# A change to a kernel

A Trainium2 kernel in raw Bass. Each change is traced through the code before it is run; then its result is given, and at the end why.

## The inputs

From the reference program:

~~~python
kernel_name = 'mk_flamingo_gated_d2_seqx_r8_7550d1'
~~~

The reference program's inputs, by name, type and shape:

~~~text
x: float32 [32, 100, 256]
ctx_512: float32 [32, 1444, 64]
g_xattn: float32 [2]
g_ffn: float32 [2]
L0_xattn_Wq: float32 [256, 256]
L0_xattn_Wkv_expand: float32 [512, 64]
L0_xattn_Wout: float32 [256, 256]
L0_ffn_router_w: float32 [8, 256]
L0_ffn_w_gate: float32 [8, 176, 256]
L0_ffn_w_up: float32 [8, 176, 256]
L0_ffn_w_down: float32 [8, 256, 176]
L1_xattn_Wq: float32 [2048, 256]
L1_xattn_w_kc_q: float32 [16, 128, 192]
L1_xattn_w_kc_kv: float32 [16, 128, 64]
L1_xattn_W_qr: float32 [16, 192, 64]
L1_xattn_W_kr: float32 [16, 64, 64]
L1_xattn_Wo: float32 [256, 2048]
L1_ffn_w1: float32 [1024, 256]
L1_ffn_b1: float32 [1024]
L1_ffn_gamma: float32 [1024]
L1_ffn_beta: float32 [1024]
L1_ffn_w2: float32 [256, 1024]
L1_ffn_b2: float32 [256]
~~~

## The kernel

This version passes the check below. Parts that the changes do not touch are left out, as marked.

~~~python
from contextlib import ExitStack
import concourse.bass as bass
from concourse import mybir
F32 = mybir.dt.float32
F32R = mybir.dt.float32r
BF16 = mybir.dt.bfloat16
U32 = mybir.dt.uint32
ALU = mybir.AluOpType
ACT = mybir.ActivationFunctionType
AX = mybir.AxisListType
B, S, D = 32, 100, 256
LK, DL = 1444, 64
G = 4
NG = B // G
T = G * S
KT = D // 128
H = 16
HD = D // H
E, I = 8, 176
IT = E * I // 128
HK, CQ, R = 128, 192, 64
HALF = CQ // 2
NT = 12
KP = 121
CH = 2
CQS = H * S // CH
QT = [128] * 6 + [32]
F = 1024
EPS = 1e-5
PRIMED = 1
ROUND = 12582912.0
def keys_of(r):
    return KP if r < 4 else KP - 1
# ... lines 34 to 42 left out
def phase_load(nc, ctx, sem, io, m):
    loaded, gates = sem("inputs_loaded"), sem("gates_ready")
    with nc.Block() as block:
# ... lines 46 to 55 left out
        def _(a):
            a.wait_ge(loaded, 16 * 7)
            a.activation(m.tg[:], m.gates[:], ACT.Tanh).then_inc(gates, 1)
        @block.vector
        def _(v):
# ... lines 61 to 67 stand in the diff
    with ExitStack() as ctx:
        sb = lambda n, s, d=F32: ctx.enter_context(nc.sbuf_tensor(n, s, d))
        ps = lambda n, s, d=F32: ctx.enter_context(nc.psum_tensor(n, s, d))
        def count(name):
            counters.append(sem(name))
            return counters[-1]
# ... lines 74 to 77 left out
        wo = sb("a_wo", [128, KT, D])
# ... lines 79 to 84 stand in the diff
        xn = sb("a_xn", [S, G, D])
        xt = [sb(f"a_xt{i}", [128, KT, T], F32R) for i in range(2)]
        latt = [sb(f"a_latt{i}", [DL, T], F32R) for i in range(2)]
        qt = sb("a_qt", [128, KT, T])
        kt = sb("a_kt", [128, KT, T])
# ... lines 90 to 93 left out
        prob = sb("a_prob", [S, NQ, 4, S])
        pt = sb("a_pt", [S, 2, 4, S])
        rden = sb("a_rden", [S, H])
        cn = sb("a_cn", [S, D])
        ct = sb("a_ct", [128, KT, S])
        s_ps = ps("a_s_ps", [128, 4, 512])
        p_ps = ps("a_p_ps", [128, 2, 512])
        o_ps = ps("a_o_ps", [128, 512])
        f_ps = ps("a_f_ps", [128, 512])
        w_loaded, w_ready = sem("a_w_loaded"), count("a_w_ready")
        ln, rstd_ready, xn_ready = count("a_ln"), count("a_rstd_ready"), count("a_xn_ready")
        dense_mm, dense_out = count("a_dense_mm"), count("a_dense_out")
        kbd_ready, split_hi, latg_ready = count("a_kbd_ready"), count("a_split_hi"), count("a_latg_ready")
        s_ready, max_ready, diff_ready = count("a_s_ready"), count("a_max_ready"), count("a_diff_ready")
        prob_ready, pt_ready, pt_copied, pv_done = count("a_prob_ready"), count("a_pt_ready"), count("a_pt_copied"), count("a_pv_done")
# ... lines 109 to 115 stand in the diff
            def _(sp):
                for c in counters:
                    sp.sem_inc(c, PRIMED)
# ... lines 119 to 136 left out
            def _(v):
                v.wait_ge(w_loaded, 16 * NLOAD)
                for raw, w in ((wq_raw, wq), (wk_raw, wk), (wv_raw, wv)):
                    v.tensor_copy(w[0][:], raw[:]).then_inc(w_ready, 1)
                v.wait_ge(w_ready, PRIMED + 3)
                for raw, w in ((wq_raw, wq), (wk_raw, wk), (wv_raw, wv)):
                    v.tensor_tensor(w[1][:], raw[:], w[0][:].bitcast(F32), ALU.subtract).then_inc(w_ready, 1)
# ... lines 144 to 149 stand in the diff
                    xg = lambda j: m.x[:, bass.ds((it * G + j) * D, D)]
                    layernorm_stats(v, xg, stats, mv, ve, G, ln, it * (2 * G + 1), m.carrier)
                    v.wait_ge(rstd_ready, PRIMED + it + 1)
                    for j in range(G):
                        v.tensor_scalar(xn[:, j, :], xg(j), mv[:, j, 0:1], rstd[:, j:j + 1],
                                        ALU.subtract, ALU.mult).then_inc(xn_ready, 1)
                    for n in range(ND):
                        v.wait_ge(dense_mm, PRIMED + it * ND + n + 1)
                        src = p_ps[:, n % 2, 0:T]
# ... lines 159 to 231 left out
            def _(pe):
                pe.wait_ge(w_ready, PRIMED + NW)
                with pe.Fori(0, NG) as it:
# ... lines 235 to 265 left out
                    for n in range(2):
                        out_of(7 + n)
                        for j in range(2):
                            cols = slice((2 * n + j) * S, (2 * n + j + 1) * S)
                            for i, (w, x) in enumerate(((0, 0), (0, 1), (1, 0))):
                                mm = pe.matmul(p_ps[0:S, (7 + n) % 2, j * D:(j + 1) * D], latt[x][:, cols], wv[w][:],
                                               start=(i == 0), stop=(i == 2))
                        mm.then_inc(dense_mm, 1)
                    def scores(b, q):
                        n = it * G * NQ + b * NQ + q
# ... lines 276 to 282 stand in the diff
                        mm.then_inc(s_ready, 1)
                    pe.wait_ge(dense_out, PRIMED + (it + 1) * ND)
                    for q in range(NQ):
                        scores(0, q)
# ... lines 287 to 319 left out
def phase_moe(nc, outer, sem, io, m):
    counters = []
    with ExitStack() as ctx:
        sb = lambda n, s, d=F32: ctx.enter_context(nc.sbuf_tensor(n, s, d))
        ps = lambda n, s, d=F32: ctx.enter_context(nc.psum_tensor(n, s, d))
        def count(name):
            counters.append(sem(name))
            return counters[-1]
# ... lines 328 to 337 left out
        stats, mv, ve, rstd = sb("b_stats", [S, G, 6]), sb("b_mv", [S, G, 2]), sb("b_ve", [S, G]), sb("b_rstd", [S, G])
        xn = sb("b_xn", [S, G, D])
        xt = [sb(f"b_xt{i}", [128, KT, T], F32R) for i in range(2)]
# ... lines 341 to 351 left out
        w_loaded, w_ready, raw_split = sem("b_w_loaded"), count("b_w_ready"), count("b_raw_split")
        ln, rstd_ready, xn_ready = count("b_ln"), count("b_rstd_ready"), count("b_xn_ready")
# ... lines 354 to 358 left out
        x_added = count("b_x_added")
        NW = 8
# ... lines 361 to 527 left out
def phase_l1_weights(nc, outer, sem, io, m):
    with ExitStack() as ctx:
        sb = lambda n, s, d=F32: ctx.enter_context(nc.sbuf_tensor(n, s, d))
        ps = lambda n, s, d=F32: ctx.enter_context(nc.psum_tensor(n, s, d))
# ... lines 532 to 538 left out
        m_mm, m_out, c_mm, c_out = sem("w_m_mm"), sem("w_m_out"), sem("w_c_mm"), sem("w_c_out")
        with nc.Block() as block:
# ... lines 541 to 571 left out
            def _(v):
                for h in range(H):
                    v.wait_ge(a_mm, h + 1)
                    src = a_ps[:, h % 4, 0:KT * CQ].rearrange("p (k q) -> p k q", k=KT)
                    v.tensor_copy(m.a[0][:, :, h, :], src).then_inc(a_hi, 1)
                    v.wait_ge(a_hi, h + 1)
                    v.tensor_tensor(m.a[1][:, :, h, :], src, m.a[0][:, :, h, :].bitcast(F32), ALU.subtract).then_inc(a_out, 1)
            @block.scalar
            def _(a):
# ... lines 581 to 597 stand in the diff
            counters.append(sem(name))
            return counters[-1]
# ... lines 600 to 638 stand in the diff
                for c in counters:
                    sp.sem_inc(c, PRIMED)
                sp.dma_start(qcos[:], io["qcos"]).then_inc(t_loaded, 16)
                sp.dma_start(qsin[:], io["qsin"]).then_inc(t_loaded, 16)
                sp.dma_start(kcos[:], io["kcos"]).then_inc(t_loaded, 16)
                sp.dma_start(ksin[:], io["ksin"]).then_inc(t_loaded, 16)
                with sp.Fori(0, B) as b:
                    sp.wait_ge(kva_ready, PRIMED + b * 2)
                    src = io["ctx_512"][bass.ds(b, 1)].rearrange("b l d -> (b l) d")
# ... lines 648 to 650 left out
                    sp.dma_start(kv[120:121, 4:NT, :], src[1432:1440].unsqueeze(0)).then_inc(kv_loaded, 16)
                sp.wait_ge(kv_loaded, B * 48)
                sp.wait_ge(t_loaded, 16 * 4)
            @block.gpsimd
# ... lines 655 to 705 stand in the diff
                        v.tensor_scalar(xn[:, j, :], xg(j), mv[:, j, 0:1], rstd[:, j:j + 1],
                                        ALU.subtract, ALU.mult).then_inc(xn_ready, 1)
                    for k in range(KT):
                        v.wait_ge(xt_ps_ready, PRIMED + it * KT + k + 1)
                        v.tensor_copy(xt[0][:, k, :], m_ps[:, k, 0:T]).then_inc(split_hi, 1)
# ... lines 711 to 782 stand in the diff
                        for j in range(G):
# ... lines 784 to 893 stand in the diff
    with ExitStack() as ctx:
        sb = lambda n, s, d=F32: ctx.enter_context(nc.sbuf_tensor(n, s, d))
        ps = lambda n, s, d=F32: ctx.enter_context(nc.psum_tensor(n, s, d))
        def count(name):
            counters.append(sem(name))
            return counters[-1]
        w1r, w2r = sb("d_w1r", [128, KT, F]), sb("d_w2r", [128, FT, D])
# ... lines 901 to 906 stand in the diff
        xmax, xinv, xscale, xdeq = (sb(f"d_x{n}", [S, G]) for n in ("max", "inv", "scale", "deq"))
        xq = sb("d_xq", [S, G, D], BF16)
        xqt = sb("d_xqt", [128, KT, T], BF16)
# ... lines 910 to 913 left out
        hq = sb("d_hq", [S, G, F], BF16)
# ... lines 915 to 917 left out
        t_ps = ps("d_t_ps", [128, 2, 1024], BF16)
        y_ps = ps("d_y_ps", [128, 2, 512])
        loaded, w_ready, w_sum = sem("d_loaded"), count("d_w_ready"), count("d_w_sum")
        vec, rstd_ready, hrstd_ready = count("d_vec"), count("d_rstd_ready"), count("d_hrstd_ready")
# ... lines 922 to 925 left out
        y_ready, x_added, stored, res_ready = count("d_y_ready"), count("d_x_added"), sem("d_stored"), count("d_res_ready")
        NPRE = 16
        NV = 17 + 11 * G
        with nc.Block() as block:
# ... lines 930 to 958 left out
            def _(v):
                v.wait_ge(loaded, 16 * 6)
                n = [0]
                def pre(ins):
                    ins.then_inc(w_ready, 1)
                    n[0] += 1
                    v.wait_ge(w_ready, PRIMED + n[0])
# ... lines 966 to 970 left out
                pre(v.reciprocal(wscale[:], wmean[:]))
                pre(v.tensor_scalar(wmean[:], wmean[:], 1.0 / 127.0, None, ALU.mult))
                for i, (r_, w) in enumerate(((w1r, w1), (w2r, w2))):
                    pre(v.tensor_scalar(r_[:], r_[:], wscale[:, i:i + 1], ROUND, ALU.mult, ALU.add))
# ... lines 975 to 981 stand in the diff
                with v.Fori(0, NG) as it:
                    xg = lambda j: m.x[:, bass.ds((it * G + j) * D, D)]
                    layernorm_stats(v, xg, stats, mv, ve, G, vec, it * NV, m.carrier)
# ... lines 985 to 1061 left out
            def _(pe):
                pe.wait_ge(w_ready, PRIMED + 3)
                pe.matmul(h_ps[:, 0, 0:2], ones[:], wabs[:], start=True, stop=True).then_inc(w_sum, 1)
                pe.wait_ge(w_ready, PRIMED + NPRE)
                with pe.Fori(0, NG) as it:
# ... lines 1067 to 1073 stand in the diff
                        if j >= 2:
                            pe.wait_ge(h1_ready, PRIMED + it * G + j - 1)
# ... lines 1076 to 1080 left out
                    for j in range(G):
                        nb = it * G + j
                        pe.wait_ge(hq_ready, PRIMED + nb + 1)
# ... lines 1084 to 1090 stand in the diff
                            mm = pe.matmul(y_ps[0:S, j // 2, (j % 2) * D:(j % 2 + 1) * D], hqt[:, j % 2, f, :], w2[:, f, :],
# ... lines 1092 to 1096 left out
def build(nc, io):
    with ExitStack() as outer:
        sb = lambda n, s, d=F32: outer.enter_context(nc.sbuf_tensor(n, s, d))
# ... lines 1100 to 1106 stand in the diff
        phase_load(nc, outer, sem, io, m)
# ... lines 1108 to 1111 left out
        if STOP >= 3:
# ... lines 1113 to 1119 stand in the diff
        if STOP >= 4:
# ... lines 1121 to 1158 left out
def kernel(**inputs):
# ... lines 1160 to 1182 left out
    for n, v in lay.items():
        arrays[f"in_{n}"] = v
        io[n] = nc.dram_tensor(f"in_{n}", v.shape, F32, kind="ExternalInput").ap()
    io["out"] = nc.dram_tensor("out_rows", (B, S, D), F32, kind="ExternalOutput").ap()
# ... lines 1187 to 1189 left out
~~~

## The check

Each version is built for the chip and then run in the instruction-level simulator with its race detector on. The run must end, and the outputs must be finite and agree with the reference within bounds. A version can fail by a data race, a semaphore race, a deadlock, NaN or inf, wrong values, a read of memory that it has not written, or a refusal by the build. The simulator fills memory that was never written with NaN and refuses most reads of bytes that still belong to an earlier tile.

## Change 1, to the kernel above

~~~diff
--- before.py
+++ after.py
@@ -61,7 +61,6 @@
             v.memset(m.mhalf[:], -0.5).then_inc(gates, 1)
             v.wait_ge(loaded, 16 * 7)
             v.tensor_copy(m.identr[:], m.ident[:]).then_inc(gates, 1)
-            v.tensor_copy(m.identb[:], m.ident[:]).then_inc(gates, 1)
 def phase_l0_attention(nc, outer, sem, io, m):
     NQ = 4
     counters = []
@@ -79,6 +78,7 @@
         lat = sb("a_lat", [S, B * DL])
         mask_raw = sb("a_mask_raw", [S, S])
         mask = sb("a_mask", [S, 4, S], BF16)
+        identb = sb("a_identb", [128, 128], BF16)
         headsel_raw, headsel = sb("a_headsel_raw", [128, 8]), sb("a_headsel", [128, 8, S])
         latg = sb("a_latg", [S, G + 1, DL])
         stats, mv, ve, rstd = sb("a_stats", [S, G, 6]), sb("a_mv", [S, G, 2]), sb("a_ve", [S, G]), sb("a_rstd", [S, G])
@@ -109,7 +109,7 @@
         rden_ready, cn_ready, ct_ready, ct_copied = count("a_rden_ready"), count("a_cn_ready"), count("a_ct_ready"), count("a_ct_copied")
         f_ready, x_added = count("a_f_ready"), count("a_x_added")
         NLOAD = 7
-        NW = 10
+        NW = 11
         ND = 9
         with nc.Block() as block:
             @block.sync
@@ -144,6 +144,7 @@
                 v.tensor_copy(mask[:], mask_raw[:].unsqueeze(1).broadcast_to((S, 4, S))).then_inc(w_ready, 1)
                 v.memset(va[:, :, :, HD], 1.0).then_inc(w_ready, 1)
                 v.memset(latg[:, G, :], 0.0).then_inc(w_ready, 1)
+                v.tensor_copy(identb[:], m.ident[:]).then_inc(w_ready, 1)
                 v.tensor_copy(headsel[:], headsel_raw[:].unsqueeze(2).broadcast_to((128, 8, S))).then_inc(w_ready, 1)
                 v.wait_ge(w_ready, PRIMED + NW)
                 with v.Fori(0, NG) as it:
@@ -276,7 +277,7 @@
                         pe.wait_ge(kbd_ready, PRIMED + it * G + b + 1)
                         pe.wait_ge(diff_ready, PRIMED + n - NQ + 1 if b > 0 else it * G * NQ)
                         o = s_ps[0:S, q, 0:4 * S]
-                        pe.matmul(o, m.identb[0:S, 0:S], mask[:].rearrange("p h k -> p (h k)"), start=True, stop=False)
+                        pe.matmul(o, identb[0:S, 0:S], mask[:].rearrange("p h k -> p (h k)"), start=True, stop=False)
                         mm = pe.matmul(o, qt[:, q // 2, b * S:(b + 1) * S],
                                        kbd[b % 2][:, q // 2, 4 * (q % 2):4 * (q % 2) + 4, :].rearrange("p h k -> p (h k)"),
                                        start=False, stop=True)
@@ -581,17 +582,15 @@
                 for h in range(H):
                     a.wait_ge(m_mm, h + 1)
                     src = b_ps[0:HALF, h % 2, 0:2 * DL].rearrange("p (i d) -> p i d", i=2)
-                    for i in range(2):
-                        ins = a.activation(m.mqk[:, :, h, i * DL:(i + 1) * DL], src, ACT.Copy)
-                    ins.then_inc(m_out, 1)
+                    a.activation(m.mqk[:, :, h, :], src, ACT.Copy).then_inc(m_out, 1)
                 for hh in range(H // 2):
                     a.wait_ge(c_mm, hh + 1)
                     a.activation(m.cvo[:, hh, :], b_ps[:, 2 + hh % 2, 0:D], ACT.Copy).then_inc(c_out, 1)
 def phase_l1_attention(nc, outer, sem, io, m):
-    NCH = B * CH
     NQT = len(QT)
-    counters = []
+    HEADS = [2 * i for i in range(H // 2)] + [2 * i + 1 for i in range(H // 2)]
     with ExitStack() as ctx:
+        counters = []
         sb = lambda n, s, d=F32: ctx.enter_context(nc.sbuf_tensor(n, s, d))
         ps = lambda n, s, d=F32: ctx.enter_context(nc.psum_tensor(n, s, d))
         def count(name):
@@ -600,39 +599,61 @@
         qcos, qsin = sb("c_qcos", [HALF, 2, S]), sb("c_qsin", [HALF, 2, S])
         kcos, ksin = sb("c_kcos", [KP, NT, DL]), sb("c_ksin", [KP, NT, DL])
         stats, mv, ve, rstd = sb("c_stats", [S, G, 6]), sb("c_mv", [S, G, 2]), sb("c_ve", [S, G]), sb("c_rstd", [S, G])
-        xn = sb("c_xn", [S, G, D])
         xt = [sb(f"c_xt{i}", [128, KT, T], F32R) for i in range(2)]
-        rot = sb("c_rot", [HALF, 2, 2, T])
-        qg = sb("c_qg", [128, G, CH * CQS])
-        q1 = sb("c_q1", [128, CH * CQS], F32R)
-        q2 = sb("c_q2", [65, CH * CQS], F32R)
+        q1 = sb("c_q1", [128, G, CH * CQS], F32R)
+        q2 = sb("c_q2", [65, G, CH * CQS], F32R)
         kv = sb("c_kv", [KP, NT, DL])
-        ks = sb("c_ks", [KP, NT, DL])
-        kva = sb("c_kva", [KP, NT, DL + 1])
-        k1 = sb("c_k1", [128, NT * KP], F32R)
-        k2 = sb("c_k2", [65, NT * KP], F32R)
+        kva = [sb(f"c_kva{i}", [KP, NT, DL + 1]) for i in range(2)]
+        k1 = [sb(f"c_k1{i}", [128, NT * KP], F32R) for i in range(2)]
+        k2 = [sb(f"c_k2{i}", [65, NT * KP], F32R) for i in range(2)]
         mneg = sb("c_mneg", [128, NQT, 65], F32R)
-        prob = sb("c_prob", [KP, 3, CQS])
+        prob = sb("c_prob", [KP, 2, CQS])
         rc, rs = (prob[0:HALF, i, :].rearrange("p (i n) -> p i n", i=2) for i in range(2))
+        late = sb("c_late", [128, NQT * CH * DL + CQS])
+        xn = late[0:S, 0:G * D].rearrange("p (b d) -> p b d", b=G)
+        rot = late[0:HALF, 0:4 * T].rearrange("p (a i n) -> p a i n", a=2, i=2)
+        cn = late[:, 0:NQT * CH * DL].rearrange("p (t c d) -> p t c d", t=NQT, c=CH)
+        ct = late[:, NQT * CH * DL:]
         rden = sb("c_rden", [128, NQT])
-        cn = sb("c_cn", [128, NQT, CH, DL])
-        ct = sb("c_ct", [128, CQS])
         s_ps = ps("c_s_ps", [128, 2, 2, 512])
         m_ps = ps("c_m_ps", [128, 3, 512])
         o_ps = ps("c_o_ps", [128, 512])
+        m_flat = m_ps[:, :, :].rearrange("p a n -> p (a n)")
         t_loaded, consts = sem("c_t_loaded"), count("c_consts")
         ln, rstd_ready, xn_ready = count("c_ln"), count("c_rstd_ready"), count("c_xn_ready")
         xt_ps_ready, split_hi, xt_ready = count("c_xt_ps_ready"), count("c_split_hi"), count("c_xt_ready")
         wide_ready, roped, rot_ready = count("c_wide_ready"), count("c_roped"), count("c_rot_ready")
-        qg_ps_ready, qg_ready = count("c_qg_ps_ready"), count("c_qg_ready")
+        q_ps_ready, q1_ready, q2_ready = count("c_q_ps_ready"), count("c_q1_ready"), count("c_q2_ready")
         kv_loaded, kv_roped, kva_ready = sem("c_kv_loaded"), count("c_kv_roped"), count("c_kva_ready")
         kt_ready, k1_hi, k1_ready, k2_ready = count("c_kt_ready"), count("c_k1_hi"), count("c_k1_ready"), count("c_k2_ready")
-        q1_ready, q2_ready = count("c_q1_ready"), count("c_q2_ready")
         maxs_ready, mneg_ready, row_ready, row_copied = count("c_maxs_ready"), count("c_mneg_ready"), count("c_row_ready"), count("c_row_copied")
         s_ready, prob_ready, pv_done = count("c_s_ready"), count("c_prob_ready"), count("c_pv_done")
         rden_ready, cn_ready, ct_ps_ready, ct_ready = count("c_rden_ready"), count("c_cn_ready"), count("c_ct_ps_ready"), count("c_ct_ready")
         f_ready, x_added = count("c_f_ready"), count("c_x_added")
         parts = ((0, 0), (0, 1), (1, 0))
+        def beside_head(i):
+            if i == 3:
+                return [("keys", 0)]
+            if i >= 11:
+                return [("max", 0, 0, t) for t in range(NQT) if t * 5 // NQT == i - 11] + ([("row", 0, 0)] if i == 15 else [])
+            return []
+        def beside_tile(j, c, r):
+            todo = []
+            if c == 0:
+                if j > 0 and r in (1, 2):
+                    todo.append(("turn", j - 1) if r == 1 else ("project", j - 1))
+                if 3 <= r < 3 + NQT:
+                    todo.append(("max", j, 1, r - 3))
+                if r == 11:
+                    todo.append(("row", j, 1))
+            elif j + 1 < G:
+                if r == 1:
+                    todo.append(("keys", j + 1))
+                if 3 <= r < 3 + NQT:
+                    todo.append(("max", j + 1, 0, r - 3))
+                if r == 11:
+                    todo.append(("row", j + 1, 0))
+            return todo
         with nc.Block() as block:
             @block.sync
             def _(sp):
@@ -655,51 +676,89 @@
             def _(g):
                 g.wait_ge(t_loaded, 16 * 4)
                 with g.Fori(0, NG) as it:
-                    g.wait_ge(ln, PRIMED + (it + 1) * (2 * G + 1))
-                    g.tensor_tensor(rstd[:], ve[:], m.mhalf[0:S, 0:G], ALU.pow).then_inc(rstd_ready, 1)
-                    for h in range(H):
-                        n = it * H + h
-                        g.wait_ge(roped, PRIMED + 2 * (n + 1))
-                        if h >= 2:
-                            g.wait_ge(qg_ps_ready, PRIMED + n - 1)
-                        for i in range(2):
-                            ins = g.tensor_tensor(rot[:, h % 2, i, :], rc[:, i, :], rs[:, 1 - i, :], ALU.add)
-                        ins.then_inc(rot_ready, 1)
-                    with g.Fori(0, G) as j:
+                    def rotate_keys(j):
                         b = it * G + j
                         g.wait_ge(kv_loaded, (b + 1) * 48)
-                        g.tensor_tensor(ks[:], kv[:], ksin[:], ALU.mult).then_inc(kv_roped, 1)
-                        g.tensor_tensor(kv[:], kv[:], kcos[:], ALU.mult).then_inc(kv_roped, 1)
-                        g.wait_ge(kv_roped, PRIMED + (b + 1) * 2)
-                        g.wait_ge(pv_done, PRIMED + b * CH * NT)
+                        if j >= 2:
+                            g.wait_ge(pv_done, PRIMED + (b - 1) * CH * NT)
+                        else:
+                            g.wait_ge(pv_done, PRIMED + it * G * CH * NT)
+                        g.tensor_tensor(kva[j % 2][:, :, 0:DL], kv[:], kcos[:], ALU.mult).then_inc(kv_roped, 1)
+                        g.wait_ge(kv_roped, PRIMED + 2 * b + 1)
+                        g.tensor_tensor(kv[:], kv[:], ksin[:], ALU.mult).then_inc(kv_roped, 1)
+                        g.wait_ge(kv_roped, PRIMED + 2 * b + 2)
                         for i in range(2):
                             c0 = slice(i * DL // 2, (i + 1) * DL // 2)
                             c1 = slice((1 - i) * DL // 2, (2 - i) * DL // 2)
-                            g.tensor_tensor(kva[:, :, c0], kv[:, :, c0], ks[:, :, c1], ALU.add).then_inc(kva_ready, 1)
-                        g.wait_ge(k1_hi, PRIMED + (b + 1) * 3)
+                            g.tensor_tensor(kva[j % 2][:, :, c0], kva[j % 2][:, :, c0], kv[:, :, c1], ALU.add).then_inc(kva_ready, 1)
+                    def copy_keys(j):
+                        g.wait_ge(k1_hi, PRIMED + (it * G + j + 1) * 3)
                         g.sem_inc(m.carrier, 1)
-                        g.tensor_copy(k2[0:DL, :], k1[0:DL, :]).then_inc(k2_ready, 1)
-            def normalise(v, b, c):
-                ch = b * CH + c
-                v.wait_ge(pv_done, PRIMED + (ch + 1) * NT)
-                o = o_ps[:, 0:NQT * (DL + 1)].rearrange("p (t d) -> p t d", t=NQT)
-                last = QT[-1]
-                v.reciprocal(rden[:, 0:NQT - 1], o[:, 0:NQT - 1, DL]).then_inc(rden_ready, 1)
-                v.reciprocal(rden[0:last, NQT - 1:NQT], o[0:last, NQT - 1, DL:DL + 1]).then_inc(rden_ready, 1)
-                v.wait_ge(rden_ready, PRIMED + (ch + 1) * 2)
-                v.tensor_tensor(cn[:, 0:NQT - 1, c, :], o[:, 0:NQT - 1, 0:DL],
-                                rden[:, 0:NQT - 1].unsqueeze(2).broadcast_to((128, NQT - 1, DL)), ALU.mult).then_inc(cn_ready, 1)
-                v.tensor_scalar(cn[0:last, NQT - 1, c, :], o[0:last, NQT - 1, 0:DL], rden[0:last, NQT - 1:NQT], None,
-                                ALU.mult).then_inc(cn_ready, 1)
+                        g.tensor_copy(k2[j % 2][0:DL, :], k1[j % 2][0:DL, :]).then_inc(k2_ready, 1)
+                    g.wait_ge(ln, PRIMED + (it + 1) * (2 * G + 1))
+                    g.tensor_tensor(rstd[:], ve[:], m.mhalf[0:S, 0:G], ALU.pow).then_inc(rstd_ready, 1)
+                    rotate_keys(0)
+                    for i in range(H):
+                        n = it * H + i
+                        g.wait_ge(roped, PRIMED + 2 * (n + 1))
+                        if i >= 2:
+                            g.wait_ge(q_ps_ready, PRIMED + n - 1)
+                        for a in range(2):
+                            ins = g.tensor_tensor(rot[:, i % 2, a, :], rc[:, a, :], rs[:, 1 - a, :], ALU.add)
+                        ins.then_inc(rot_ready, 1)
+                        if i == 5:
+                            copy_keys(0)
+                    for j in range(1, G):
+                        rotate_keys(j)
+                        copy_keys(j)
             @block.vector
             def _(v):
                 v.wait_ge(t_loaded, 16 * 4)
-                v.memset(kva[:, :, DL], 1.0).then_inc(consts, 1)
-                v.memset(k2[DL:DL + 1, :].bitcast(F32), 1.0).then_inc(consts, 1)
+                for i in range(2):
+                    v.memset(kva[i][:, :, DL], 1.0).then_inc(consts, 1)
+                    v.memset(k2[i][DL:DL + 1, :].bitcast(F32), 1.0).then_inc(consts, 1)
                 v.memset(mneg[:].bitcast(F32), 0.0).then_inc(consts, 1)
-                v.wait_ge(consts, PRIMED + 3)
+                v.wait_ge(consts, PRIMED + 5)
                 with v.Fori(0, NG) as it:
                     xg = lambda j: m.x[:, bass.ds((it * G + j) * D, D)]
+                    def split_keys(j):
+                        b = it * G + j
+                        for k in range(3):
+                            cols = slice(k * 4 * KP, (k + 1) * 4 * KP)
+                            v.wait_ge(kt_ready, PRIMED + b * 3 + k + 1)
+                            v.tensor_copy(k1[j % 2][0:DL, cols], m_ps[0:DL, k, 0:4 * KP]).then_inc(k1_hi, 1)
+                            v.wait_ge(k1_hi, PRIMED + b * 3 + k + 1)
+                            v.tensor_tensor(k1[j % 2][DL:128, cols], m_ps[0:DL, k, 0:4 * KP], k1[j % 2][0:DL, cols].bitcast(F32),
+                                            ALU.subtract).then_inc(k1_ready, 1)
+                    def reduce_max(j, c, t):
+                        ch, n = (it * G + j) * CH + c, QT[t]
+                        v.wait_ge(maxs_ready, PRIMED + ch * NQT + t + 1)
+                        v.tensor_reduce(mneg[0:n, t, DL:DL + 1], m_ps[0:n, :, 0:4 * KP], AX.XY, ALU.max, negate=True).then_inc(mneg_ready, 1)
+                    def copy_row(j, c):
+                        ch = (it * G + j) * CH + c
+                        v.wait_ge(row_ready, PRIMED + ch + 1)
+                        v.tensor_copy(q2[DL:DL + 1, j, c * CQS:(c + 1) * CQS], m_flat[DL:DL + 1, 0:CQS]).then_inc(row_copied, 1)
+                    def normalise(j, c):
+                        ch = (it * G + j) * CH + c
+                        v.wait_ge(pv_done, PRIMED + (ch + 1) * NT)
+                        o = o_ps[:, 0:NQT * (DL + 1)].rearrange("p (t d) -> p t d", t=NQT)
+                        last = QT[-1]
+                        v.reciprocal(rden[:, 0:NQT - 1], o[:, 0:NQT - 1, DL]).then_inc(rden_ready, 1)
+                        v.reciprocal(rden[0:last, NQT - 1:NQT], o[0:last, NQT - 1, DL:DL + 1]).then_inc(rden_ready, 1)
+                        v.wait_ge(rden_ready, PRIMED + (ch + 1) * 2)
+                        if c == 0 and j > 0:
+                            v.wait_ge(ct_ps_ready, PRIMED + it * G + j)
+                        v.tensor_tensor(cn[:, 0:NQT - 1, c, :], o[:, 0:NQT - 1, 0:DL],
+                                        rden[:, 0:NQT - 1].unsqueeze(2).broadcast_to((128, NQT - 1, DL)), ALU.mult).then_inc(cn_ready, 1)
+                        v.tensor_scalar(cn[0:last, NQT - 1, c, :], o[0:last, NQT - 1, 0:DL], rden[0:last, NQT - 1:NQT], None,
+                                        ALU.mult).then_inc(cn_ready, 1)
+                    def add_x(j):
+                        v.wait_ge(f_ready, PRIMED + it * G + j + 1)
+                        v.scalar_tensor_tensor(xg(j), m_ps[0:S, 2, 0:D], m.tg[0:S, 1:2], xg(j), ALU.mult, ALU.add).then_inc(x_added, 1)
+                    def beside(todo):
+                        for what, *at in todo:
+                            if what in ("keys", "max", "row", "project"):
+                                {"keys": split_keys, "max": reduce_max, "row": copy_row, "project": add_x}[what](*at)
                     layernorm_stats(v, xg, stats, mv, ve, G, ln, it * (2 * G + 1), m.carrier)
                     v.wait_ge(rstd_ready, PRIMED + it + 1)
                     for j in range(G):
@@ -711,72 +770,65 @@
                         v.wait_ge(split_hi, PRIMED + it * KT + k + 1)
                         v.tensor_tensor(xt[1][:, k, :], m_ps[:, k, 0:T], xt[0][:, k, :].bitcast(F32), ALU.subtract).then_inc(xt_ready, 1)
                     table = lambda a: a[:].unsqueeze(2).broadcast_to((HALF, 2, G, S))
-                    for h in range(H):
-                        n = it * H + h
+                    def low_queries(i):
+                        n, h = it * H + i, HEADS[i]
+                        cols = slice((h % 2) * CQS + (h // 2) * S, (h % 2) * CQS + (h // 2 + 1) * S)
+                        v.wait_ge(q1_ready, PRIMED + 2 * n + 1)
+                        v.tensor_tensor(q2[0:DL, :, cols], o_ps[0:DL, 0:T].rearrange("p (b s) -> p b s", b=G),
+                                        q1[0:DL, :, cols].bitcast(F32), ALU.subtract).then_inc(q2_ready, 1)
+                    for i in range(H):
+                        n = it * H + i
                         v.wait_ge(wide_ready, PRIMED + n + 1)
-                        if h >= 1:
+                        if i >= 1:
                             v.wait_ge(rot_ready, PRIMED + n)
-                        src = s_ps[0:HALF, h % 2, :, 0:T].rearrange("p i (b s) -> p i b s", b=G)
+                        src = s_ps[0:HALF, i % 2, :, 0:T].rearrange("p i (b s) -> p i b s", b=G)
                         v.tensor_tensor(rc.rearrange("p i (b s) -> p i b s", b=G), src, table(qcos), ALU.mult).then_inc(roped, 1)
                         v.tensor_tensor(rs.rearrange("p i (b s) -> p i b s", b=G), src, table(qsin), ALU.mult).then_inc(roped, 1)
-                    v.wait_ge(qg_ready, PRIMED + (it + 1) * H)
-                    v.sem_inc(m.carrier, 1)
-                    with v.Fori(0, G) as j:
-                        b = it * G + j
-                        qj = qg[:, bass.ds(j, 1), :].rearrange("p a n -> p (a n)")
-                        v.tensor_copy(q1[:], qj).then_inc(q1_ready, 1)
-                        v.wait_ge(q1_ready, PRIMED + b + 1)
-                        v.tensor_tensor(q2[0:DL, :], qg[0:DL, bass.ds(j, 1), :].rearrange("p a n -> p (a n)"),
-                                        q1[0:DL, :].bitcast(F32), ALU.subtract).then_inc(q2_ready, 1)
-                        for k in range(3):
-                            cols = slice(k * 4 * KP, (k + 1) * 4 * KP)
-                            v.wait_ge(kt_ready, PRIMED + b * 3 + k + 1)
-                            v.tensor_copy(k1[0:DL, cols], m_ps[0:DL, k, 0:4 * KP]).then_inc(k1_hi, 1)
-                            v.wait_ge(k1_hi, PRIMED + b * 3 + k + 1)
-                            v.tensor_tensor(k1[DL:128, cols], m_ps[0:DL, k, 0:4 * KP], k1[0:DL, cols].bitcast(F32),
-                                            ALU.subtract).then_inc(k1_ready, 1)
+                        if i >= 2:
+                            low_queries(i - 2)
+                        beside(beside_head(i))
+                    low_queries(H - 2)
+                    low_queries(H - 1)
+                    for j in range(G):
                         for c in range(CH):
-                            ch = b * CH + c
-                            for t, n in enumerate(QT):
-                                v.wait_ge(maxs_ready, PRIMED + ch * NQT + t + 1)
-                                v.tensor_reduce(mneg[0:n, t, DL:DL + 1], m_ps[0:n, :, 0:4 * KP], AX.XY, ALU.max,
-                                                negate=True).then_inc(mneg_ready, 1)
-                            v.wait_ge(row_ready, PRIMED + ch + 1)
-                            v.tensor_copy(q2[DL:DL + 1, c * CQS:(c + 1) * CQS],
-                                          m_ps[DL:DL + 1, :, :].rearrange("p a n -> p (a n)")[:, 0:CQS]).then_inc(row_copied, 1)
-                            if c == 1:
-                                normalise(v, b, 0)
-                        normalise(v, b, 1)
-                        v.wait_ge(f_ready, PRIMED + b + 1)
-                        xs = m.x[:, bass.ds(b * D, D)]
-                        v.scalar_tensor_tensor(xs, o_ps[0:S, 0:D], m.tg[0:S, 1:2], xs, ALU.mult, ALU.add).then_inc(x_added, 1)
+                            for r in range(NT):
+                                if r == 0 and (j, c) != (0, 0):
+                                    normalise(j if c else j - 1, 1 - c)
+                                beside(beside_tile(j, c, r))
+                    normalise(G - 1, 1)
+                    add_x(G - 1)
                     v.wait_ge(x_added, PRIMED + (it + 1) * G)
-            def qps(h):
-                return m_ps[:, 2, 0:T] if h % 2 == 0 else o_ps[:, 0:T]
             @block.scalar
             def _(a):
                 with a.Fori(0, NG) as it:
-                    for h in range(H):
-                        a.wait_ge(qg_ps_ready, PRIMED + it * H + h + 1)
-                        c, hh = h % 2, h // 2
-                        dst = qg[:, :, c * CQS + hh * S:c * CQS + (hh + 1) * S]
-                        a.activation(dst, qps(h).rearrange("p (b s) -> p b s", b=G), ACT.Copy).then_inc(qg_ready, 1)
-                    with a.Fori(0, G) as j:
+                    for i in range(H):
+                        n, h = it * H + i, HEADS[i]
+                        cols = slice((h % 2) * CQS + (h // 2) * S, (h % 2) * CQS + (h // 2 + 1) * S)
+                        a.wait_ge(q_ps_ready, PRIMED + n + 1)
+                        for half in range(2):
+                            a.activation(q1[half * DL:(half + 1) * DL, :, cols], o_ps[0:DL, 0:T].rearrange("p (b s) -> p b s", b=G),
+                                         ACT.Copy).then_inc(q1_ready, 1)
+                    for j in range(G):
                         b = it * G + j
+                        def copy_turned(jj):
+                            a.wait_ge(ct_ps_ready, PRIMED + it * G + jj + 1)
+                            a.activation(ct, m_flat[:, 0:CQS], ACT.Copy).then_inc(ct_ready, 1)
                         for c in range(CH):
                             for r in range(NT):
                                 n = (b * CH + c) * NT + r
                                 a.wait_ge(s_ready, PRIMED + n + 1)
-                                if c * NT + r >= 3:
-                                    a.wait_ge(pv_done, PRIMED + n - 2)
+                                if (j * CH + c) * NT + r >= 2:
+                                    a.wait_ge(pv_done, PRIMED + n - 1)
                                 k = keys_of(r)
-                                a.activation(prob[0:k, r % 3, :].rearrange("p (i n) -> p i n", i=2),
+                                a.activation(prob[0:k, r % 2, :].rearrange("p (i n) -> p i n", i=2),
                                              s_ps[0:k, r % 2, :, 0:CQS // 2], ACT.Exp).then_inc(prob_ready, 1)
-                        a.wait_ge(ct_ps_ready, PRIMED + b + 1)
-                        a.activation(ct[:], m_ps[:, :, :].rearrange("p a n -> p (a n)")[:, 0:CQS], ACT.Copy).then_inc(ct_ready, 1)
+                                for what, *at in beside_tile(j, c, r):
+                                    if what == "turn":
+                                        copy_turned(*at)
+                    copy_turned(G - 1)
             @block.tensor
             def _(pe):
-                pe.wait_ge(consts, PRIMED + 3)
+                pe.wait_ge(consts, PRIMED + 5)
                 with pe.Fori(0, NG) as it:
                     pe.wait_ge(xn_ready, PRIMED + (it + 1) * G)
                     for k in range(KT):
@@ -784,110 +836,112 @@
                             mm = pe.transpose(m_ps[:, k, j * S:(j + 1) * S], xn[:, j, k * 128:(k + 1) * 128], m.ident[0:S, 0:S])
                         mm.then_inc(xt_ps_ready, 1)
                     pe.wait_ge(xt_ready, PRIMED + (it + 1) * KT)
-                    def wide(h):
-                        if h >= 2:
-                            pe.wait_ge(roped, PRIMED + 2 * (it * H + h - 1))
-                        for i in range(2):
+                    def wide(i):
+                        if i >= 2:
+                            pe.wait_ge(roped, PRIMED + 2 * (it * H + i - 1))
+                        for a in range(2):
                             for p, (w, x) in enumerate(parts):
                                 for k in range(KT):
-                                    mm = pe.matmul(s_ps[0:HALF, h % 2, i, 0:T], m.a[w][:, k, h, i * HALF:(i + 1) * HALF], xt[x][:, k, :],
+                                    mm = pe.matmul(s_ps[0:HALF, i % 2, a, 0:T], m.a[w][:, k, HEADS[i], a * HALF:(a + 1) * HALF], xt[x][:, k, :],
                                                    start=(p == 0 and k == 0), stop=(p == 2 and k == KT - 1))
                         mm.then_inc(wide_ready, 1)
-                    def absorbed(h):
-                        n = it * H + h
+                    def absorbed(i):
+                        n = it * H + i
                         pe.wait_ge(rot_ready, PRIMED + n + 1)
-                        if h >= 2:
-                            pe.wait_ge(qg_ready, PRIMED + n - 1)
-                        for i in range(2):
-                            mm = pe.matmul(qps(h), m.mqk[:, i, h, :], rot[:, h % 2, i, :], start=(i == 0), stop=(i == 1))
-                        mm.then_inc(qg_ps_ready, 1)
-                    wide(0)
-                    wide(1)
-                    for h in range(2, H):
-                        wide(h)
-                        absorbed(h - 2)
-                    absorbed(H - 2)
-                    absorbed(H - 1)
-                    with pe.Fori(0, G) as j:
+                        if i >= 1:
+                            pe.wait_ge(q2_ready, PRIMED + n)
+                            pe.wait_ge(q1_ready, PRIMED + 2 * n)
+                        for a in range(2):
+                            mm = pe.matmul(o_ps[0:DL, 0:T], m.mqk[:, a, HEADS[i], :], rot[:, i % 2, a, :], start=(a == 0), stop=(a == 1))
+                        mm.then_inc(q_ps_ready, 1)
+                    def turn_keys(j):
                         b = it * G + j
                         pe.wait_ge(kva_ready, PRIMED + (b + 1) * 2)
-                        pe.wait_ge(qg_ready, PRIMED + (it + 1) * H)
                         pe.sem_inc(m.carrier, 1)
                         for k in range(3):
                             for r in range(4 * k, 4 * k + 4):
-                                mm = pe.transpose(m_ps[0:DL, k, (r - 4 * k) * KP:(r - 4 * k + 1) * KP],
-                                                  kva[:, r, 0:DL], m.ident[0:KP, 0:KP])
+                                mm = pe.transpose(m_ps[0:DL, k, (r - 4 * k) * KP:(r - 4 * k + 1) * KP], kva[j % 2][:, r, 0:DL], m.ident[0:KP, 0:KP])
                             mm.then_inc(kt_ready, 1)
-                        pe.wait_ge(k1_ready, PRIMED + (b + 1) * 3)
-                        pe.wait_ge(q1_ready, PRIMED + b + 1)
-                        def maxima(c, t):
-                            ch = b * CH + c
-                            if t > 0:
-                                pe.wait_ge(mneg_ready, PRIMED + ch * NQT + t)
-                            n = QT[t]
-                            for k in range(3):
-                                mm = pe.matmul(m_ps[0:n, k, 0:4 * KP], q1[:, c * CQS + t * 128:c * CQS + t * 128 + n],
-                                               k1[:, k * 4 * KP:(k + 1) * 4 * KP], start=True, stop=True)
-                            mm.then_inc(maxs_ready, 1)
-                        def maxima_row(c):
-                            ch = b * CH + c
-                            pe.wait_ge(mneg_ready, PRIMED + (ch + 1) * NQT)
-                            for t, n in enumerate(QT):
-                                mm = pe.matmul(m_ps[0:DL + 1, t // 4, (t % 4) * 128:(t % 4) * 128 + n], mneg[0:n, t, :],
-                                               m.identr[0:n, 0:n], start=True, stop=True)
-                            mm.then_inc(row_ready, 1)
-                        def scores(c, r):
-                            n = (b * CH + c) * NT + r
-                            k = keys_of(r)
-                            if c * NT + r >= 2:
-                                pe.wait_ge(prob_ready, PRIMED + n - 1)
-                            for i in range(2):
-                                cols = slice(c * CQS + i * CQS // 2, c * CQS + (i + 1) * CQS // 2)
-                                o = s_ps[0:k, r % 2, i, 0:CQS // 2]
-                                pe.matmul(o, k1[:, r * KP:r * KP + k], q1[:, cols], start=True, stop=False)
-                                mm = pe.matmul(o, k2[:, r * KP:r * KP + k], q2[:, cols], start=False, stop=True)
-                            mm.then_inc(s_ready, 1)
-                        def values(c, r):
-                            n = (b * CH + c) * NT + r
-                            pe.wait_ge(prob_ready, PRIMED + n + 1)
-                            if r == 0:
-                                pe.wait_ge(cn_ready, PRIMED + (b * CH + c) * 2)
-                                if c == 0:
-                                    pe.wait_ge(x_added, PRIMED + b)
-                            k = keys_of(r)
-                            for t, w in enumerate(QT):
-                                mm = pe.matmul(o_ps[0:w, t * (DL + 1):(t + 1) * (DL + 1)], prob[0:k, r % 3, t * 128:t * 128 + w],
-                                               kva[0:k, r, :], start=(r == 0 and t == 0), stop=(r == NT - 1), skip_group_check=True)
-                            mm.then_inc(pv_done, 1)
-                        for t in range(NQT):
-                            maxima(0, t)
-                        maxima_row(0)
-                        pe.wait_ge(k2_ready, PRIMED + b + 1)
-                        pe.wait_ge(q2_ready, PRIMED + b + 1)
-                        pe.wait_ge(row_copied, PRIMED + b * CH + 1)
-                        for r in range(NT):
-                            scores(0, r)
-                            if 1 <= r < 1 + NQT:
-                                maxima(1, r - 1)
-                            if r == 9:
-                                maxima_row(1)
-                            if r > 0:
-                                values(0, r - 1)
-                        pe.wait_ge(row_copied, PRIMED + b * CH + 2)
-                        scores(1, 0)
-                        values(0, NT - 1)
-                        for r in range(1, NT):
-                            scores(1, r)
-                            values(1, r - 1)
-                        values(1, NT - 1)
-                        pe.wait_ge(cn_ready, PRIMED + (b + 1) * CH * 2)
+                    def maxima(j, c, t):
+                        ch, n = (it * G + j) * CH + c, QT[t]
+                        if t > 0:
+                            pe.wait_ge(mneg_ready, PRIMED + ch * NQT + t)
+                        elif c == 0:
+                            pe.wait_ge(k1_ready, PRIMED + (it * G + j + 1) * 3)
+                            pe.wait_ge(q1_ready, PRIMED + 2 * (it * H + (H // 2 if j == 0 else H)))
+                        elif j > 0:
+                            pe.wait_ge(x_added, PRIMED + it * G + j)
+                        else:
+                            pe.wait_ge(q1_ready, PRIMED + 2 * (it + 1) * H)
+                        for k in range(3):
+                            mm = pe.matmul(m_ps[0:n, k, 0:4 * KP], q1[:, j, c * CQS + t * 128:c * CQS + t * 128 + n],
+                                           k1[j % 2][:, k * 4 * KP:(k + 1) * 4 * KP], start=True, stop=True)
+                        mm.then_inc(maxs_ready, 1)
+                    def maxima_row(j, c):
+                        ch = (it * G + j) * CH + c
+                        pe.wait_ge(mneg_ready, PRIMED + (ch + 1) * NQT)
+                        for t, n in enumerate(QT):
+                            mm = pe.matmul(m_ps[0:DL + 1, t // 4, (t % 4) * 128:(t % 4) * 128 + n], mneg[0:n, t, :],
+                                           m.identr[0:n, 0:n], start=True, stop=True)
+                        mm.then_inc(row_ready, 1)
+                    def turn_outputs(j):
+                        pe.wait_ge(cn_ready, PRIMED + (it * G + j + 1) * CH * 2)
+                        pe.wait_ge(row_copied, PRIMED + (it * G + j) * CH + (3 if j + 1 < G else 2))
                         for t, w in enumerate(QT):
                             mm = pe.transpose(m_ps[:, t // 4, (t % 4) * 128:(t % 4) * 128 + w], cn[0:w, t, :, :], m.ident[0:w, 0:w])
                         mm.then_inc(ct_ps_ready, 1)
-                        pe.wait_ge(ct_ready, PRIMED + b + 1)
+                    def project(j):
+                        pe.wait_ge(ct_ready, PRIMED + it * G + j + 1)
                         for hh in range(H // 2):
-                            mm = pe.matmul(o_ps[0:S, 0:D], ct[:, hh * S:(hh + 1) * S], m.cvo[:, hh, :], start=(hh == 0), stop=(hh == H // 2 - 1))
+                            mm = pe.matmul(m_ps[0:S, 2, 0:D], ct[:, hh * S:(hh + 1) * S], m.cvo[:, hh, :], start=(hh == 0), stop=(hh == H // 2 - 1))
                         mm.then_inc(f_ready, 1)
+                    def beside(todo):
+                        for what, *at in todo:
+                            {"keys": turn_keys, "max": maxima, "row": maxima_row, "turn": turn_outputs, "project": project}[what](*at)
+                    def scores(j, c, r):
+                        n = ((it * G + j) * CH + c) * NT + r
+                        k = keys_of(r)
+                        if (j * CH + c) * NT + r >= 2:
+                            pe.wait_ge(prob_ready, PRIMED + n - 1)
+                        if r == 0:
+                            pe.wait_ge(row_copied, PRIMED + (it * G + j) * CH + c + 1)
+                            pe.wait_ge(k2_ready, PRIMED + it * G + j + 1)
+                        for i in range(2):
+                            cols = slice(c * CQS + i * CQS // 2, c * CQS + (i + 1) * CQS // 2)
+                            o = s_ps[0:k, r % 2, i, 0:CQS // 2]
+                            pe.matmul(o, k1[j % 2][:, r * KP:r * KP + k], q1[:, j, cols], start=True, stop=False)
+                            mm = pe.matmul(o, k2[j % 2][:, r * KP:r * KP + k], q2[:, j, cols], start=False, stop=True)
+                        mm.then_inc(s_ready, 1)
+                    def values(j, c, r):
+                        n = ((it * G + j) * CH + c) * NT + r
+                        pe.wait_ge(prob_ready, PRIMED + n + 1)
+                        if r == 0 and (j, c) != (0, 0):
+                            pe.wait_ge(cn_ready, PRIMED + ((it * G + j) * CH + c) * 2)
+                        k = keys_of(r)
+                        for t, w in enumerate(QT):
+                            mm = pe.matmul(o_ps[0:w, t * (DL + 1):(t + 1) * (DL + 1)], prob[0:k, r % 2, t * 128:t * 128 + w],
+                                           kva[j % 2][0:k, r, :], start=(r == 0 and t == 0), stop=(r == NT - 1), skip_group_check=True)
+                        mm.then_inc(pv_done, 1)
+                    for i in range(H):
+                        wide(i)
+                        if i >= 2:
+                            absorbed(i - 2)
+                        beside(beside_head(i))
+                    absorbed(H - 2)
+                    absorbed(H - 1)
+                    pe.wait_ge(q2_ready, PRIMED + (it + 1) * H)
+                    before = None
+                    for j in range(G):
+                        for c in range(CH):
+                            for r in range(NT):
+                                scores(j, c, r)
+                                beside(beside_tile(j, c, r))
+                                if before:
+                                    values(*before)
+                                before = (j, c, r)
+                    values(*before)
+                    turn_outputs(G - 1)
+                    project(G - 1)
 def phase_l1_ffn(nc, outer, sem, io, m):
     FT = F // 128
     counters = []
@@ -901,6 +955,7 @@
         w1, w2 = sb("d_w1", [128, KT, F], BF16), sb("d_w2", [128, FT, D], BF16)
         b1, gamma, beta, b2 = sb("d_b1", [S, F]), sb("d_gamma", [S, F]), sb("d_beta", [S, F]), sb("d_b2", [S, D])
         ones = sb("d_ones", [128, 128])
+        identb = sb("d_identb", [128, 128], BF16)
         wabs, wmean, wscale = sb("d_wabs", [128, 2]), sb("d_wmean", [128, 2]), sb("d_wscale", [128, 2])
         stats, mv, ve, rstd = sb("d_stats", [S, G, 6]), sb("d_mv", [S, G, 2]), sb("d_ve", [S, G]), sb("d_rstd", [S, G])
         xn = sb("d_xn", [S, G, D])
@@ -975,7 +1030,7 @@
                     pre(v.tensor_scalar(r_[:], r_[:], -ROUND, 1.0, ALU.add, ALU.min))
                     pre(v.tensor_scalar(w[:], r_[:], -1.0, None, ALU.max))
                 pre(v.tensor_scalar(b2[:], b2[:], m.tg[0:S, 3:4], None, ALU.mult))
-                pre(v.memset(xmax[:], 0.0))
+                pre(v.tensor_copy(identb[:], m.ident[:]))
                 pre(v.memset(hmax[:], 0.0))
                 pre(v.memset(xinv[:], 0.0))
                 assert n[0] == NPRE
@@ -1067,7 +1122,7 @@
                     pe.wait_ge(vec, PRIMED + it * NV + 2 * G + 1 + G + 5 + 3)
                     for k in range(KT):
                         for j in range(G):
-                            mm = pe.transpose(t_ps[:, 0, (k * G + j) * S:(k * G + j + 1) * S], xq[:, j, k * 128:(k + 1) * 128], m.identb[0:S, 0:S])
+                            mm = pe.transpose(t_ps[:, 0, (k * G + j) * S:(k * G + j + 1) * S], xq[:, j, k * 128:(k + 1) * 128], identb[0:S, 0:S])
                     mm.then_inc(xt_ps_ready, 1)
                     pe.wait_ge(xt_ready, PRIMED + it + 1)
                     for j in range(G):
@@ -1084,7 +1139,7 @@
                         if j == 0:
                             pe.wait_ge(x_added, PRIMED + it * G)
                         for f in range(FT):
-                            mm = pe.transpose(t_ps[:, 1, f * S:(f + 1) * S], hq[:, j, f * 128:(f + 1) * 128], m.identb[0:S, 0:S])
+                            mm = pe.transpose(t_ps[:, 1, f * S:(f + 1) * S], hq[:, j, f * 128:(f + 1) * 128], identb[0:S, 0:S])
                         mm.then_inc(ht_ps_ready, 1)
                         pe.wait_ge(ht_ready, PRIMED + nb + 1)
                         for f in range(FT):
@@ -1100,7 +1155,7 @@
         sem = lambda n: outer.enter_context(nc.semaphore(n))
         m = Shared()
         m.x = sb("x_rows", [S, B * D])
-        m.ident, m.identr, m.identb = sb("ident", [128, 128]), sb("identr", [128, 128], F32R), sb("identb", [128, 128], BF16)
+        m.ident, m.identr = sb("ident", [128, 128]), sb("identr", [128, 128], F32R)
         m.gates, m.tg = sb("gates", [128, 4]), sb("tanh_gates", [128, 4])
         m.mhalf = sb("minus_half", [128, G])
         m.carrier = sem("wait_carrier")
@@ -1113,7 +1168,7 @@
             with ExitStack() as l1:
                 sl = lambda n, s, d=F32: l1.enter_context(nc.sbuf_tensor(n, s, d))
                 m.a = [sl(f"l1_a{i}", [128, KT, H, CQ], F32R) for i in range(2)]
-                m.mqk = sl("l1_mqk", [HALF, 2, H, 2 * DL])
+                m.mqk = sl("l1_mqk", [HALF, 2, H, DL])
                 m.cvo = sl("l1_cvo", [128, H // 2, D])
                 phase_l1_weights(nc, outer, sem, io, m)
                 phase_l1_attention(nc, outer, sem, io, m)
~~~

### Trace

1. The hunks, in order.
 - Load: the `m.identb` copy and its `gates` increment go.
 - L0: `a_identb` is added, `NW` goes 10 to 11, one copy increments `w_ready`, and `scores` reads `identb`.
 - L1 weights: `m.mqk` shrinks from `2 * DL` to `DL` with one write.
 - L1 attention declarations: `q1`, `q2` for all G batches; `kva`, `k1`, `k2` doubled; `prob` has 2 slots; `late` overlays `xn`, `rot`, `cn`, `ct`; `m_flat`; new semaphores `q_ps_ready`, `q1_ready`, `q2_ready`.
 - GpSimd: key rotation in `kva`/`kv`.
 - Vector, Scalar, Tensor: the head loop uses only `o_ps` for queries, and the key, maximum and output steps are interleaved through `beside_head` and `beside_tile`.
 - FFN: `d_identb` replaces the `xmax` memset; two transposes read it.
 - Build: `m.identb` is gone, `m.mqk` is smaller.

2. Load, L0, FFN. `a_identb` is written before `v.wait_ge(w_ready, PRIMED + NW)`, and PE waits for the same 11, so the read is covered. FFN keeps `NPRE = 16`, because one `pre` replaces another. Whether `xmax` is fully written before its first read, and whether some other line waits on `gates`, lies in left-out lines; the printed ones show neither as a fault.

3. Space in L1 attention, bytes per partition.
 - Outer: 32768 + 512 + 512 + 48 = 33840. Weights: `m.a` 49152, `mqk` 8192, `cvo` 8192. Subtotal 99376.
 - Tables 1600 + 6144, statistics 160, `xt` 6400, `q1` and `q2` 51200, `kv` 3072, `kva` 6240, `k1` and `k2` 23232, `mneg` 1820, `prob` 6400, `late` 6784, `rden` 28: 113080.
 - Total 212456. The Trainium skill's SBUF page gives 224 - 16, about 208 KiB usable, about 212,800. The margin is about 350 bytes. Rounding each tensor to 32 adds about 184 and still fits. PSUM is 4 + 3 + 1 = 8 banks.

4. Head loop, progress. At PE step i: `wide(i)` needs `roped` through head i-2, then `absorbed(i-2)` needs `rot` i-2 and `q2_ready` through i-3. Vector step i ropes i, then runs `low_queries(i-2)`. For i=2: `absorbed(0)` waits only for rot 0; the low part of head 0 follows at Vector step 2; `absorbed(1)` at PE step 3 waits for it. For i=15, `absorbed(13)` needs low 12, done at Vector step 14. GpSimd at i waits `PRIMED + n - 1`, that is `absorbed` through i-2, the last reader of that `rot` slot. No cycle.

5. Keys in the head loop. `rotate_keys(0)` precedes the heads on GpSimd, so PE step 3 finds `kva_ready`; Vector step 3 splits the keys; GpSimd's `copy_keys(0)` at i=5 waits for those three `k1_hi`. `m_ps` was last read for `xt`, closed by `xt_ready`. At step 11 the first maximum waits `q1_ready` of 2 * 8: `HEADS` puts the even heads first, and these fill exactly chunk 0. `t * 5 // 7` places t = 0,1 / 2 / 3,4 / 5 / 6 at steps 11 to 15, and the row at 15; both engines use the same list.

6. `o_ps` between Scalar and Vector. Is the bank shared unsafely? `low_queries` waits `PRIMED + 2 * n + 1`, the first of two Scalar copies, so the second Scalar copy can read `o_ps` while Vector reads it. No bytes are written, so values cannot differ by order. The Trainium skill's PSUM page nevertheless says ScalarE-read with VectorE-read in one bank and quadrant raises a collision on hardware. Whether the simulator's detector counts two reads is not settled by the code. The next write is closed: `absorbed` waits both `q2_ready` of n and `q1_ready` of 2n. This suspicion stays open as a read-read overlap.

7. The first `values` after the heads: PE waits all `q2_ready`, but does the last Scalar copy of head 15 still read `o_ps`? `values` waits `prob_ready`, whose Exp comes after that copy in Scalar's queue, which the skill calls strict FIFO. Closed.

8. Overlays in `late`. `rot` covers floats 0 to 1600, over `xn` (0 to 1024), `cn` (0 to 896) and `ct` (896 to 1696). `rot` is first written after `roped`, hence after `wide`, `xt_ready` and the `xn` transposes. `cn` is first written after `pv_done`, which PE reaches after every `absorbed`. On the next trip `xn` follows `add_x(G - 1)`, whose `f_ready` follows every read of `cn` and `ct`. `rc`/`rs` in `prob` are read by GpSimd before `absorbed(15)`, and Exp 0 follows. Each closes.

9. Tile loop, middle trip, j=1. At (1,0,0) PE issues scores, then `values(0,1,11)`; Vector's `normalise(0,1)` can finish. At (1,0,1) `turn_outputs(0)` waits `cn_ready` of 4 and `row_copied` of 3, supplied by the row for (1,0) at (0,1,11). Scalar copies `ct` after Exp (1,0,1); PE projects into bank 2 at r=2 after `ct_ready`; Vector adds; the maximum for (1,1,0) waits `x_added` of 1. `m_ps` is handed on in order. At (1,1,0) `scores` waits the row, so `turn_keys(2)` at r=1 overwrites a read row.
 Its `kva[0]` needs `pv_done` of 24, batch 0, met at (1,0,0). `normalise(1,0)` waits `ct_ps_ready` of 1 before it overwrites `cn`.

10. `prob` with two slots: Exp n waits `pv_done` of n-1, so tile n-2 is consumed; PE reaches `values(n-2)` in step n-1. `k1[(j+1)%2]` is split after `normalise(j, 0)`, so batch j-1 has no scores left; its `k2` copy precedes those scores through `k2_ready`. `kv` is reloaded only after both additions, at `kva_ready` of 2b, and `kv_roped` of 2b+1 separates the cosine read from the in-place sine write. Last trip: `turn_outputs(3)` uses `row_copied` + 2, all rows that exist, and `copy_turned(G - 1)` matches it. No cycle, no stale slot.

11. Values: `q1` carries the rounded query in both halves, `k1` high and low keys, `q2` the remainder and the negated maximum, `k2` high keys and ones; the product is the former one. `mqk` without its duplicate matches the two Scalar copies.

12. Weighing: the riskiest new accesses are the `o_ps` overlap of step 6, two reads with every write held back, and the margin of about 350 bytes. A flag on read against read would be the likeliest failure; nothing else printed stays open. The forecast is a pass.

Verdict before the run: it passes the check (chance of passing: 71 in 100).

### Result

The version failed with a data race.

~~~text
PsumBankConflict: PSUM bank conflict (core 0): DVE READ(c_o_ps) and the earlier Activation READ(c_o_ps) both use PSUM bank 7, partitions 0-31, and nothing orders them: the earlier instruction is Activation instruction #411 and engine DVE is only synchronized with Activation instructions through #410.
Prior Instruction I-3176 : ACT Activation out=[dt.float32r@c_q1_set+409600:[[6400, 64], [1600, 4], [1, 100]]] in=[dt.float32@c_o_ps_set:[[512, 64], [1, 400]], 0, 1, 0] func=ActivationFunctionType.Copy  update:S[c_q1_ready]++1
Current Instruction I-2488 : DVE TensorTensor wait:S[c_q1_ready]>=R[DVE_tmp_2485] out=[dt.float32r@c_q2_set:[[6400, 64], [1600, 4], [1, 100]]] in=[dt.float32@c_o_ps_set:[[512, 64], [1, 400]], dt.float32@c_q1_set:[[6400, 64], [1600, 4], [1, 100]]] op=AluOpType.subtract  update:S[c_q2_ready]++1
~~~

## Trying a fix

Step 6 found this overlap and left it open. Activation #411 is the second Scalar copy of a head; DVE is synchronized only through #410, the first, and both read `c_o_ps` in bank 7. The Vector wait in `low_queries` has to count both copies.

~~~diff
--- before.py
+++ after.py
@@ -774,5 +774,5 @@
                         n, h = it * H + i, HEADS[i]
                         cols = slice((h % 2) * CQS + (h // 2) * S, (h % 2) * CQS + (h // 2 + 1) * S)
-                        v.wait_ge(q1_ready, PRIMED + 2 * n + 1)
+                        v.wait_ge(q1_ready, PRIMED + 2 * (n + 1))
                         v.tensor_tensor(q2[0:DL, :, cols], o_ps[0:DL, 0:T].rearrange("p (b s) -> p b s", b=G),
                                         q1[0:DL, :, cols].bitcast(F32), ALU.subtract).then_inc(q2_ready, 1)
~~~

Each head adds two to `q1_ready`, so `PRIMED + 2 * (n + 1)` puts both Scalar reads before the Vector read. Scalar needs only `q_ps_ready` for them, so no cycle arises. The next `absorbed` still waits for `q2_ready`, which holds back the next write and the next copies. The other banks read by both engines are handed over through PE. No space or count changes; a second, hidden fault in the long tile loop is the remaining risk. Chance of passing: 86 in 100.

The patched version passed the check.

The run confirms the patch: with the count raised to both copies, the version passes; it was not run on a chip. It cures the fault by real ordering. It gives up the overlap of Vector's subtract with the second Scalar copy and keeps the rest of the change. The `q1_ready` wait in `absorbed` now repeats what `q2_ready` implies, and the code shows no second place to mend.

## Why change 1 failed

The deciding rule is on the Trainium skill's PSUM page: two engines may not use one bank and quadrant at once, reads against reads included. On a chip an overlap of the two reads would raise `PSUM_COLLISION`, mostly with wrong data for the readers. This kernel on a chip: not run.

Before the change only Scalar read the absorbed queries from PSUM, through `qps(h)`; Vector worked from `qg` in SBUF.

The trace in hindsight. Step 6 found the exact pair and then let it go. It says "No bytes are written, so values cannot differ by order", which the PSUM page contradicts: colliding readers mostly get wrong data. The step cites that page's collision of two reads, then leaves open whether the detector counts them. The forecast should have followed the rule.

Step 12 repeats the error: it calls the overlap "two reads with every write held back", names a flag on it the likeliest failure, and still forecasts a pass.

The recount of step 3 holds: 212456 bytes, about 350 below about 212,800, about 184 of rounding. Step 1 is wrong on one point: of the three semaphores it calls new, only `q_ps_ready` is. The kernel before the change already declared `q1_ready` and `q2_ready`, which now count per head instead of per batch. No second fault showed in the patched version's run.

To carry over. When a change makes a second engine read a PSUM bank that another engine still reads, check that each read of the one in that bank and quadrant is ordered before or after each read of the other, since two reads collide too. Where the second reader follows, its wait has to cover, directly or through a third engine, the last of the first engine's reads, and not only the one whose result it needs.
